# A change to a kernel

A Trainium2 kernel in raw Bass. Each change is traced through the code before it is run; then its result is given, and at the end why.

## The inputs

From the reference program:

~~~python
kernel_name = 'mk_prb_d2_jaxref_r8_0c3c84'
~~~

The reference program's inputs, by name, type and shape:

~~~text
L0_attn_x: float32 [8, 512, 128]
L0_attn_Q: float32 [64, 128, 16]
L0_attn_K: float32 [64, 128, 16]
L0_attn_V: float32 [64, 128, 16]
L0_attn_W: float32 [128, 64, 16]
L0_ffn_router_weight: float32 [32, 128]
L0_ffn_e_score_bias: float32 [32]
L0_ffn_gate_up_proj: float32 [32, 128, 128]
L0_ffn_down_proj: float32 [32, 128, 64]
L0_ffn_shared_gate_w: float32 [128, 128]
L0_ffn_shared_up_w: float32 [128, 128]
L0_ffn_shared_down_w: float32 [128, 128]
L1_attn_norm_w: float32 [128]
L1_attn_Wq: float32 [128, 128]
L1_attn_Wk: float32 [128, 64]
L1_attn_Wv: float32 [128, 64]
L1_attn_Wo: float32 [128, 128]
L1_attn_gate: float32 []
L1_attn_log_temperature: float32 []
L1_ffn_qweights: int32 [6, 128, 128]
L1_ffn_scales: float32 [6, 128, 8]
L1_ffn_biases: float32 [6, 128]
L1_ffn_lora_a: float32 [6, 32, 128]
L1_ffn_lora_b: float32 [6, 128, 32]
L1_ffn_ln_gamma: float32 [3, 128]
L1_ffn_ln_beta: float32 [3, 128]
~~~

## The kernel

This version passes the check below. Parts that the changes do not touch are left out, as marked.

~~~python
from contextlib import ExitStack
import concourse.bass as bass
from concourse import mybir
F32 = mybir.dt.float32
F32R = mybir.dt.float32r
BF16 = mybir.dt.bfloat16
I32 = mybir.dt.int32
U32 = mybir.dt.uint32
ACT = mybir.ActivationFunctionType
ALU = mybir.AluOpType
AX = mybir.AxisListType.X
P = 128
B, T, D = 8, 512, 128
TILES = T // P
H0, DQ = 16, 64
PAIRS = H0 // 2
E, I, TOPK = 32, 64, 6
# ... lines 18 to 20 left out
R, GROUP, NLIN = 32, 16, 6
# ... lines 22 to 32 left out
ROUNDS0 = B * PAIRS
TT = B * TILES
# ... lines 35 to 45 left out
ROUNDS1 = B * 2
# ... lines 47 to 53 left out
class Chain:
    def __init__(self, eng, sem, base):
        self.eng, self.sem, self.base, self.n = eng, sem, base, 0
    def step(self, ins):
        ins.then_inc(self.sem, 1)
        self.n += 1
        self.eng.wait_ge(self.sem, self.base + self.n)
        return self
def build(nc, a, out_dram):
    with ExitStack() as ctx:
        def sb(name, shape, dt=F32):
            return ctx.enter_context(nc.sbuf_tensor(name, shape, dt))
        def sem(name):
            return ctx.enter_context(nc.semaphore(name))
        x_all = sb("x_all", [P, B, TILES, D])
        v_all = sb("v_all", [P, TILES, H0 * DQ])
        with ExitStack() as first:
            wqkv_hi = first.enter_context(nc.sbuf_tensor("wqkv_hi", [P, 3, PAIRS, P], F32R))
            with ExitStack() as raw:
                wqkv_raw = raw.enter_context(nc.sbuf_tensor("wqkv_raw", [P, 3, PAIRS, P], F32))
            wqkv_lo = first.enter_context(nc.sbuf_tensor("wqkv_lo", [P, 3, PAIRS, P], F32R))
        pt1 = sb("pt1", [P, 2, TILES, TILES, P])
        wqkv_rest = sb("wqkv_rest", [P, 2 * 3 * PAIRS * P - 2 * TILES * TILES * P])
        down = sb("down", [P, UNITS, D])
        w_out0 = sb("w_out0", [P, PAIRS, D])
        rw_raw = sb("rw_raw", [P, E])
        rw_hi = sb("rw_hi", [P, E], F32R)
        rw_lo = sb("rw_lo", [P, E], F32R)
        ebias = sb("ebias", [P, E])
        wqkv1 = sb("wqkv1", [P, QKV1])
        norm_w = sb("norm_w", [P, 1])
        wo1 = sb("wo1", [P, D])
        gate1 = sb("gate1", [P, 1])
        temp1 = sb("temp1", [P, 2])
        lin = sb("lin", [P, NLIN, D])
        bias_col = sb("bias_col", [P, NLIN])
        bias_bf = sb("bias_bf", [P, NLIN, D], BF16)
        bias_on = sb("bias_on", [P, P], BF16)
        ln_g = sb("ln_g", [P, BLOCKS])
        ln_b = sb("ln_b", [P, BLOCKS])
        ident = sb("ident", [P, P])
        later0 = sb("later0", [P, P // DQ, P], BF16)
        later1 = sb("later1", [P, P // HD1, P], BF16)
        hide0 = sb("hide0", [P, DQ], BF16)
        hide1 = sb("hide1", [P, HD1], BF16)
        mhalf = sb("mhalf", [P, TT])
        stats = sb("stats", [P, TT, 6])
        mv = sb("mv", [P, TT, 2])
        var = sb("var", [P, TT])
        rstd = sb("rstd", [P, TT])
        xn = sb("xn", [P, TILES, D])
        spread = xn
        xt_hi = sb("xt_hi", [P, 2, T], F32R)
        xt_lo = sb("xt_lo", [P, 2, T], F32R)
        qk_hi = sb("qk_hi", [P, 2, 2, T], F32R)
        qk_lo = sb("qk_lo", [P, 2, 2, T], F32R)
        mneg = sb("mneg", [P, 2 * TILES])
        rsum = sb("rsum", [P, 2, 2 * TILES])
        rinv0 = sb("rinv0", [P, PAIRS * 2 * TILES])
        rinv1 = sb("rinv1", [P, H1 * TILES])
        probs = sb("probs", [P, 2 * HALF])
        rrow = sb("rrow", [P, RROWS, T])
        pt = sb("pt", [P, 2, TILES, TILES, P])
        yt = sb("yt", [P, PAIRS, T])
        rl, rexp, comb = (sb(n, [P, TILES, E]) for n in ("rl", "rexp", "comb"))
        comb_et = rexp[:, :, :].rearrange("p t e -> p (t e)").rearrange("p (e t) -> p t e", t=TILES)
        combt = comb[:, :, :].rearrange("p t e -> p (t e)")
        rinv0_rows = rl[0:PAIRS * 2 * TILES, :, :].rearrange("p t e -> p (t e)")
        corr, left = (sb(n, [P, TILES, E + 2]) for n in ("corr", "left"))
        route_sum = sb("route_sum", [P, 2, TILES])
        crow = sb("crow", [P, CROWS, T])
        sg = sb("sg", [P, 2, T])
        hm = sb("hm", [P, 2, T])
        rsmall = sb("rsmall", [P, 2, TT])
# ... lines 128 to 133 stand in the diff
        with ExitStack() as first:
            gu_hi = first.enter_context(nc.sbuf_tensor("gu_hi", [P, UNITS, 2 * P], F32R))
            with ExitStack() as raw:
                gu_raw = raw.enter_context(nc.sbuf_tensor("gu_raw", [P, UNITS, 2 * P], F32))
            gu_lo = first.enter_context(nc.sbuf_tensor("gu_lo", [P, UNITS, 2 * P], F32R))
        room0 = sb("room0", [P, UNITS * 2 * P])
        room1 = sb("room1", [P, UNITS * 2 * P])
        mv_b = mv[:, :, :].rearrange("p (b t) s -> p b t s", t=TILES)
        rstd_b = rstd[:, :].rearrange("p (b t) -> p b t", t=TILES)
        flat_pt = pt[:, :, :, :, :].rearrange("p h j t q -> p (h j t q)")
        flat_yt = yt[:, :, :].rearrange("p n t -> p (n t)")
        qw = probs[:, 0:NLIN * D].rearrange("p (n d) -> p n d", n=NLIN).bitcast(I32)
        qs, bias_raw = (probs[:, k * NLIN * D:(k + 1) * NLIN * D].rearrange("p (n d) -> p n d", n=NLIN) for k in (1, 2))
        la, lb = (flat_pt[0:R, k * NLIN * D:(k + 1) * NLIN * D].rearrange("p (n d) -> p n d", n=NLIN) for k in (0, 1))
        lora = flat_pt[:, 2 * NLIN * D:3 * NLIN * D]
        room = [v_all[:, :, :].rearrange("p t n -> p (t n)"), room0[:, :], room1[:, :], flat_yt]
        def rows(v):
            return v.rearrange("p (t n) -> p t n", t=TILES)
        xn1 = [rows(room[g][:, 0:T]) for g in range(G)]
        ht = [room[g][:, T:2 * T] for g in range(G)]
        gt = [room[g][:, 2 * T:3 * T] for g in range(G)]
        zn = [rows(room[g][:, 3 * T:4 * T]) for g in range(G)]
        qkv1 = [rows(room[g][:, 4 * T:6 * T]) for g in range(G)]
        kn1 = [rows(room[g][:, 6 * T:7 * T]) for g in range(G)]
        y1t = [room[g][:, 7 * T:8 * T] for g in range(G)]
        QK = (H1 + KV1) * HD1
        sq1 = [rows(room[g][:, 6 * T:6 * T + TILES * QK]) for g in range(G)]
        psum = ctx.enter_context(nc.psum_tensor("psum", [P, 8, 512], F32))
        bank = [psum[:, i, :] for i in range(8)]
        TURN_BANK = [4, 5, 4, 5, 4]
        SUMS = bank[5]
        ACC = bank[7]
        UNIT_BANKS = [bank[0:2], bank[2:4]]
        def qk_banks(n):
            return (bank[4], bank[5]) if n < ROUNDS0 and n % PAIRS == 0 else (bank[6], bank[7])
        def rows1_bank(g):
            return bank[4] if g == G - 1 else bank[7]
        x_loaded = [sem(f"x_loaded{i}") for i in range(B)]
        wqkv_loaded = [sem(f"wqkv_loaded{i}") for i in range(3)]
# ... lines 173 to 178 stand in the diff
        ident_ready = sem("ident_ready")
        mask_ready = sem("mask_ready")
        pool_setup = sem("pool_setup")
        wqkv_hi_ready = sem("wqkv_hi_ready")
        wqkv_lo_ready = sem("wqkv_lo_ready")
        rw_hi_ready = sem("rw_hi_ready")
        rw_lo_ready = sem("rw_lo_ready")
        gu_hi_ready = sem("gu_hi_ready")
        gu_lo_ready = sem("gu_lo_ready")
        act_setup = sem("act_setup")
        lora_done = sem("lora_done")
        lora_taken = sem("lora_taken")
        lin_ready = sem("lin_ready")
        dve_chain = sem("dve_chain")
        var_ready = sem("var_ready")
        rstd_ready = sem("rstd_ready")
        row_ready = sem("row_ready")
        tr_done = sem("tr_done")
        xt_hi_ready = sem("xt_hi_ready")
        xt_lo_ready = sem("xt_lo_ready")
        logits_done = sem("logits_done")
        logits_taken = sem("logits_taken")
        rl_ready = sem("rl_ready")
        rexp_done = sem("rexp_done")
        comb_ready = sem("comb_ready")
        combt_done = sem("combt_done")
        combt_ready = sem("combt_ready")
        combt_stored = sem("combt_stored")
        crow_loaded = [sem(f"crow_loaded{i}") for i in range(CROWS)]
        qk_done = sem("qk_done")
        qk_hi_ready = sem("qk_hi_ready")
        qk_lo_ready = sem("qk_lo_ready")
        v_done = sem("v_done")
        v_taken = sem("v_taken")
        scored = sem("scored")
        max_ready = sem("max_ready")
        exp_done = sem("exp_done")
        rinv_ready = sem("rinv_ready")
        turned = sem("turned")
        pt_ready = sem("pt_ready")
        pt4_ready = sem("pt4_ready")
        spread_ready = sem("spread_ready")
        sums_turned = sem("sums_turned")
        rrow_ready = sem("rrow_ready")
        rinv0_turned = sem("rinv0_turned")
        rinv0_copied = sem("rinv0_copied")
        rinv0_stored = sem("rinv0_stored")
        rrow0_loaded = [sem(f"rrow0_loaded{i}") for i in range(RROWS)]
        y_divided = sem("y_divided")
        y_done = sem("y_done")
        y_ready = sem("y_ready")
        gu_done = sem("gu_done")
        silu_done = sem("silu_done")
        su_done = sem("su_done")
        hm_ready = sem("hm_ready")
        down_done = sem("down_done")
        acc_done = sem("acc_done")
        x1_ready = sem("x1_ready")
        rows_done = sem("rows_done")
        rows_ready = sem("rows_ready")
        x1_var_ready = sem("x1_var_ready")
        x1_rstd_ready = sem("x1_rstd_ready")
        row1_ready, tr1_done, ht_ready, xr_ready = ([sem(f"{n}{g}") for g in range(G)] for n in ("row1_ready", "tr1_done", "ht_ready", "xr_ready"))
        qkv1_done = sem("qkv1_done")
        qkv1_ready = sem("qkv1_ready")
        ss1_ready = sem("ss1_ready")
        rn1_ready = sem("rn1_ready")
        qkn_ready = sem("qkn_ready")
        lin_done = sem("lin_done")
        var1_ready = sem("var1_ready")
        nmr_ready = sem("nmr_ready")
        zn_ready = sem("zn_ready")
        znt_done = sem("znt_done")
        gt_ready = sem("gt_ready")
        f_done = sem("f_done")
        h_ready = sem("h_ready")
        ffn_done = sem("ffn_done")
        ffn_ready = sem("ffn_ready")
        stored = sem("stored")
        sums = nc.dram_tensor("sums", (B, PAIRS, 2, TILES * P), F32).ap()
        weights = nc.dram_tensor("weights", (B, E, TILES * P), F32).ap()
        def max_count(n, c):
            return n * NCH + ([1, 2, 3] if n < ROUNDS0 and n % PAIRS == 0 else [1, 3, 2])[c]
        exp_count = max_count
        def turn_count(n, s):
            return n * TURNS + [1, 2, 5, 4, 3][s]
        def turned_rows(n):
            return pt1 if n >= ROUNDS0 and n % 2 else pt
        block = ctx.enter_context(nc.Block())
# ... lines 268 to 273 stand in the diff
        GU_PIECES = [slice(0, 5), slice(5, 9), slice(9, 13), slice(13, UNITS)]
        WQKV_PIECES = [(slice(0, 2), slice(0, 1)), (slice(2, 3), slice(0, PAIRS)), (slice(0, 2), slice(1, PAIRS))]
        late_loads = [
            (down[:, :, :], a["down"]), (w_out0[:, :, :], a["w_out0"]),
            (wqkv1[:, :], a["wqkv1"]), (norm_w[:, :], a["norm_w"]), (wo1[:, :], a["wo1"]),
            (gate1[:, :], a["gate1"].partition_broadcast(P)), (temp1[:, 0:1], a["temp1"].partition_broadcast(P)),
            (bias_col[:, :], a["bias_col"]), (ln_g[:, :], a["ln_g"]), (ln_b[:, :], a["ln_b"]),
        ]
        W_LOADS = 16 * len(late_loads)
        w1_loads = [(qw, a["qw"]), (la, a["la"]), (lb, a["lb"]), (bias_raw, a["bias_row"].partition_broadcast(P))]
        w1_loads += [(qs[g * GROUP:(g + 1) * GROUP, :, :], a["qs"][g, :, :].partition_broadcast(GROUP)) for g in range(D // GROUP)]
        W1_LOADS = 16 * len(w1_loads)
        @block.sync
        def _(sp):
            def load_x(b):
                sp.dma_start(x_all[:, b, :, :], x_v[b, :, :, :]).then_inc(x_loaded[b], 16)
            wqkv_v = a["wqkv"].rearrange("p (a b n) -> p a b n", a=3, n=P)
            load_x(0)
            for i, (ab, pairs) in enumerate(WQKV_PIECES):
                sp.dma_start(wqkv_raw[:, ab, pairs, :], wqkv_v[:, ab, pairs, :]).then_inc(wqkv_loaded[i], 16)
                if i == 0:
                    sp.dma_start(rw_raw[:, :], a["router"]).then_inc(router_loaded, 16)
                    sp.dma_start(ebias[:, :], a["ebias"].partition_broadcast(P)).then_inc(router_loaded, 16)
# ... lines 297 to 304 stand in the diff
                sp.wait_ge(combt_stored, 16 * (b + 1))
            def spread_weights(b, u):
                m = b * (UNITS - 1) + u - 1
                if m >= CROWS:
                    sp.wait_ge(hm_ready, m - CROWS + 1)
                for h in range(2):
                    sp.dma_start(crow[h * I:(h + 1) * I, m % CROWS, :],
                                 weights[b, 2 * (u - 1) + h, :].partition_broadcast(I)).then_inc(crow_loaded[m % CROWS], 16)
            def store_sums(b):
                sp.wait_ge(rinv0_copied, b + 1)
                sp.dma_start(sums[b, :, :, :].rearrange("p h (t q) -> (p h t) q", q=P), rinv0_rows).then_inc(rinv0_stored, 16)
            def spread_sums0(b, p):
                n = b * PAIRS + p
                if n >= RROWS:
                    sp.wait_ge(y_divided, n - RROWS + 1)
                for h in range(2):
                    sp.dma_start(rrow[h * DQ:(h + 1) * DQ, p % RROWS, :], sums[b, p, h, :].partition_broadcast(DQ)).then_inc(rrow0_loaded[p % RROWS], 16)
            for b in range(B):
                store_weights(b)
                for u in range(1, 1 + CROWS):
                    spread_weights(b, u)
                store_sums(b)
                spread_weights(b, 1 + CROWS)
                sp.wait_ge(rinv0_stored, 16 * (b + 1))
                for p in range(RROWS):
                    spread_sums0(b, p)
                for u in range(2, UNITS):
                    if u + CROWS < UNITS:
                        spread_weights(b, u + CROWS)
                    if RROWS <= u - SUMS_AFTER + RROWS < PAIRS:
                        spread_sums0(b, u - SUMS_AFTER + RROWS)
                    if b == 0:
                        sp.wait_ge(y_done, PAIRS)
# ... lines 338 to 346 stand in the diff
            pool.memset(mhalf[:, :], -0.5).then_inc(pool_setup, 1)
            setup.n += 1
            setup.step(pool.memset(ident[:, :], 0.0))
            pool.affine_select(out=ident[:, :], in_=ident[:, :], compare_op=ALU.not_equal, fill=1.0, base=0,
                               pattern=[[-1, P]], channel_multiplier=1).then_inc(ident_ready, 1)
            def inv_sqrt0(b):
                s = slice(b * TILES, (b + 1) * TILES)
                pool.wait_ge(var_ready, b + 1)
                pool.tensor_tensor(rstd[:, s], var[:, s], mhalf[:, s], ALU.pow).then_inc(rstd_ready, 1)
            def causal_pieces(later, hide, k):
                for h in range(P // k):
                    rows_h = slice(h * k, (h + 1) * k)
                    setup.step(pool.affine_select(out=later[rows_h, :, :], in_=later[rows_h, :, :], compare_op=ALU.is_ge, fill=1.0,
                                                  base=0, pattern=[[-k, P // k], [1, P]], channel_multiplier=-1))
                    setup.step(pool.affine_select(out=hide[rows_h, :], in_=hide[rows_h, :], compare_op=ALU.not_equal, fill=NEG,
                                                  base=0, pattern=[[-1, k]], channel_multiplier=1))
            setup.step(pool.memset(later0[:, :, :], 0.0))
            setup.step(pool.memset(hide0[:, :], 0.0))
# ... lines 365 to 370 stand in the diff
                    pool.wait_ge(sums_turned, n)
                heads = rinv1[:, :].rearrange("p (h t) -> p t h", h=H1)
                pool.tensor_copy(spread[:, :, :].rearrange("p t (h m) -> p t h m", h=H1),
                                 heads.unsqueeze(3).to_broadcast([P, TILES, H1, HD1])).then_inc(spread_ready, 1)
            def divide_batch(b):
                for p in range(PAIRS):
                    n = b * PAIRS + p
                    pool.wait_ge(rrow0_loaded[n % RROWS], 32 * (n // RROWS + 1))
                    pool.wait_ge(y_ready, n + 1)
                    pool.tensor_tensor(yt[:, p, :], yt[:, p, :], rrow[:, p % RROWS, :], ALU.mult).then_inc(y_divided, 1)
            def split_gu(k):
# ... lines 382 to 387 stand in the diff
                setup.step(pool.memset(bias_on[:, :], 0.0))
                for part in range(3):
                    setup.step(pool.memset(bias_on[32 * part:32 * part + 1, :], 1.0))
                setup.step(pool.memset(later1[:, :, :], 0.0))
                setup.step(pool.memset(hide1[:, :], 0.0))
                causal_pieces(later1, hide1, HD1)
                pool.wait_ge(w1_loaded, W1_LOADS)
                for part in range(3):
                    rest = slice(32 * part, 32 * part + 32) if part else slice(0, P)
                    for k in range(part):
                        if k:
                            setup.step(pool.tensor_copy(bias_bf[rest, :, :], bias_raw[rest, :, :]))
                        setup.step(pool.tensor_tensor(bias_raw[rest, :, :], bias_raw[rest, :, :], bias_bf[rest, :, :], ALU.subtract))
                    setup.step(pool.tensor_copy(bias_bf[rest, :, :], bias_raw[rest, :, :]))
                setup.step(pool.tensor_copy(lin[:, :, :], qw))
                setup.step(pool.tensor_scalar(lin[:, :, :], lin[:, :, :], 1.0 / 7.5, -1.0, ALU.mult, ALU.add))
                setup.step(pool.tensor_tensor(lin[:, :, :], lin[:, :, :], qs, ALU.mult))
                pool.wait_ge(lora_taken, 2)
                pool.tensor_tensor(lin[:, :, :].rearrange("p i o -> p (i o)"), lin[:, :, :].rearrange("p i o -> p (i o)"), lora,
                                   ALU.add).then_inc(lin_ready, 1)
            def inv_sqrt1(b):
                s = slice(b * TILES, (b + 1) * TILES)
                pool.wait_ge(x1_var_ready, b + 1)
                setup.step(pool.tensor_tensor(rstd[:, s], var[:, s], mhalf[:, s], ALU.pow))
                pool.tensor_tensor(nmr[:, s], nmean[:, s], rstd[:, s], ALU.mult)
                setup.step(pool.tensor_tensor(rsmall[:, 1, s], rstd[:, s], rstd[:, s], ALU.mult))
                setup.step(pool.tensor_tensor(rsmall[:, 1, s], rsmall[:, 1, s], mv[:, s, 1], ALU.mult))
                setup.step(pool.tensor_scalar(rsmall[:, 1, s], rsmall[:, 1, s], EPS_RMS, None, ALU.add))
                pool.tensor_tensor(rsmall[:, 0, s], rsmall[:, 1, s], mhalf[:, s], ALU.pow).then_inc(x1_rstd_ready, 1)
            for b in range(B):
                if b < B - 1:
                    inv_sqrt0(b + 1)
                divide_batch(b)
                if b == 0:
                    second_layer_weights()
# ... lines 423 to 428 stand in the diff
                    s = slice((n0 + g) * TILES, (n0 + g + 1) * TILES)
                    pool.wait_ge(var1_ready, (q * BLOCKS + k) * G + g + 1)
                    setup.step(pool.tensor_tensor(rstd[:, s], var[:, s], mhalf[:, s], ALU.pow))
                    pool.tensor_tensor(nmr[:, s], nmean[:, s], rstd[:, s], ALU.mult).then_inc(nmr_ready, 1)
                def add_rows1(g):
                    pool.wait_ge(tr1_done[g], q + 1)
                    pool.tensor_tensor(xn1[g], xn1[g], x_all[:, n0 + g, :, :], ALU.add).then_inc(xr_ready[g], 1)
                def inv_norms(g, half):
                    c = slice(half * TILES // 2 * (H1 + KV1), (half + 1) * TILES // 2 * (H1 + KV1))
                    pool.wait_ge(ss1_ready, n0 + g + 1)
                    pool.tensor_tensor(rn1[:, g, c], ss1[:, g, c], mhalf[:, 0:TILES // 2 * (H1 + KV1)], ALU.pow).then_inc(rn1_ready, 1)
                def norm_qk(g):
                    pool.wait_ge(rn1_ready, 2 * (n0 + g) + 2)
                    rn = rn1[:, g, :].rearrange("p (t h) -> p t h", t=TILES)
                    setup.step(pool.tensor_tensor(rn[:, :, 0:H1], rn[:, :, 0:H1], temp1[:, 1:2].unsqueeze(1).to_broadcast([P, TILES, H1]), ALU.mult))
                    qv = qkv1[g][:, :, 0:H1 * HD1].rearrange("p t (h d) -> p t h d", d=HD1)
                    kv = qkv1[g][:, :, H1 * HD1:QK].rearrange("p t (h d) -> p t h d", d=HD1)
                    pool.tensor_tensor(qv, qv, rn[:, :, 0:H1].unsqueeze(3).to_broadcast([P, TILES, H1, HD1]), ALU.mult)
                    kn_v = kn1[g].rearrange("p t (h r d) -> p t h r d", r=H1 // KV1, d=HD1)
                    for r in range(H1 // KV1):
                        last = pool.tensor_tensor(kn_v[:, :, :, r, :], kv,
                                                  rn[:, :, H1:H1 + KV1].unsqueeze(3).to_broadcast([P, TILES, KV1, HD1]), ALU.mult)
                    last.then_inc(qkn_ready, 1)
                add_rows1(1)
                add_rows1(2)
                inv_sqrt(0, 0)
                inv_sqrt(0, 1)
                inv_sqrt(0, 2)
                inv_norms(0, 0)
                inv_sqrt(0, 3)
                inv_norms(0, 1)
                add_rows1(3)
                inv_sqrt(1, 0)
                norm_qk(0)
                inv_sqrt(1, 1)
                add_rows1(0)
                inv_sqrt(1, 2)
                inv_sqrt(1, 3)
                inv_norms(1, 0)
                inv_sqrt(2, 0)
                inv_sqrt(2, 1)
                inv_norms(1, 1)
                inv_sqrt(2, 2)
                inv_sqrt(2, 3)
                norm_qk(1)
                for g in range(2, G):
                    inv_norms(g, 0)
                    inv_norms(g, 1)
                    norm_qk(g)
                for g in range(G):
                    spread_sums1(n0 + g)
# ... lines 480 to 485 stand in the diff
                act.activation(table_out[:, :], mhalf[:, 0:1], func)
            act.wait_ge(pool_setup, 1)
            load_table(ACT.Exp)
            for i, (ab, pairs) in enumerate(WQKV_PIECES):
                act.wait_ge(wqkv_loaded[i], 16)
                act.activation(wqkv_hi[:, ab, pairs, :], wqkv_raw[:, ab, pairs, :], ACT.Copy).then_inc(wqkv_hi_ready, 1)
                if i == 0:
                    act.wait_ge(router_loaded, 32)
                    act.activation(rw_hi[:, :], rw_raw[:, :], ACT.Copy).then_inc(rw_hi_ready, 1)
                    act.wait_ge(tr_done, 1)
                    act.activation(xt_hi[:, 0, :], bank[4], ACT.Copy).then_inc(xt_hi_ready, 1)
            def split_gu(k):
                u = GU_PIECES[k]
                act.wait_ge(gu_loaded, 16)
                act.activation(gu_hi[:, u, :], gu_raw[:, u, :], ACT.Copy).then_inc(gu_hi_ready, 1)
            def second_layer_weights():
                act.wait_ge(w_loaded, W_LOADS)
                act.activation(wqkv1[:, :], wqkv1[:, :], ACT.Copy, scale=norm_w[:, 0:1])
                act.activation(wo1[:, :], wo1[:, :], ACT.Copy, scale=gate1[:, 0:1]).then_inc(act_setup, 1)
                act.wait_ge(lora_done, 1)
                act.activation(lora[:, 0:512], bank[4], ACT.Copy).then_inc(lora_taken, 1)
                act.activation(lora[:, 512:NLIN * D], bank[5][:, 0:NLIN * D - 512], ACT.Copy).then_inc(lora_taken, 1)
            def router_exps(b):
                act.wait_ge(rl_ready, b + 1)
                act.activation(rexp[:, :, :], rl[:, :, :], ACT.Exp).then_inc(rexp_done, 1)
            def copy_xt(b):
                act.wait_ge(tr_done, b + 1)
                act.activation(xt_hi[:, b % 2, :], bank[4], ACT.Copy).then_inc(xt_hi_ready, 1)
            def exps(rnd, c):
                act.wait_ge(max_ready, max_count(rnd, c))
                for t in CHUNKS[c]:
                    for h in range(2):
                        w, o, s = P * (t + 1), SCORE_COL[t], slice(h * TILES + t, h * TILES + t + 1)
                        last = act.activation(probs[:, h * HALF + PROB[t]:h * HALF + PROB[t] + w], bank[SCORE_BANK[c] + h][:, o:o + w],
                                              ACT.Exp, bias=mneg[:, s], accum_out=rsum[:, rnd % 2, s])
                last.then_inc(exp_done, 1)
            def take_values(b, fills):
                for f in fills:
                    t, half = f // VHALVES, f % VHALVES
                    act.wait_ge(v_done, b * FILLS + f + 1)
                    act.activation(v_all[:, t, half * 512:(half + 1) * 512], bank[4 + f % 2], ACT.Copy).then_inc(v_taken, 1)
            def round_q(n, scale):
                act.wait_ge(qk_done, n * 2 + 1)
                act.activation(qk_hi[:, n % 2, 0, :], qk_banks(n)[0], ACT.Copy, scale=scale).then_inc(qk_hi_ready, 1)
            def round_k(n):
                act.wait_ge(qk_done, n * 2 + 2)
                act.activation(qk_hi[:, n % 2, 1, :], qk_banks(n)[1], ACT.Copy).then_inc(qk_hi_ready, 1)
            def take_tile1(rnd):
                act.wait_ge(turned, turn_count(rnd, 4))
                act.activation(turned_rows(rnd)[:, :, 0:2, 1, :], bank[TURN_BANK[4]].rearrange("p (h j q) -> p h j q", h=2, q=P), ACT.Copy).then_inc(pt4_ready, 1)
            def take_sums1(n):
                act.wait_ge(sums_turned, n + 1)
                act.wait_ge(y_divided, ROUNDS0 + n)
                act.activation(rrow[:, 0, :], SUMS, ACT.Copy).then_inc(rrow_ready, 1)
            def take_sums0(b):
                act.wait_ge(rinv0_turned, b + 1)
                act.activation(rinv0_rows, SUMS[0:PAIRS * 2 * TILES, 0:P], ACT.Copy).then_inc(rinv0_copied, 1)
            def copy_y(n):
                act.wait_ge(y_done, n + 1)
                act.activation(yt[:, n % PAIRS, :], bank[6], ACT.Copy).then_inc(y_ready, 1)
            def silu(n, u):
                act.wait_ge(gu_done, n + 1)
                if u >= 3:
                    act.wait_ge(hm_ready, n // UNITS * (UNITS - 1) + u - 2)
                act.activation(sg[:, u % 2, :], UNIT_BANKS[u % 2][0], ACT.Silu).then_inc(silu_done, 1)
            def copy_combt(b):
                act.wait_ge(combt_done, b + 1)
                act.activation(combt, bank[7][:, 0:P], ACT.Copy).then_inc(combt_ready, 1)
            def first_layer(b):
                router_exps(b)
                if b == 1:
# ... lines 557 to 583 left out
                for u in range(UNITS):
                    silu(b * UNITS + u, u)
                    if b == B - 1 and u == ROWS_AFTER:
# ... lines 587 to 591 left out
                    if b < B - 1:
# ... lines 593 to 601 left out
            def norm_rows1(n0, g):
                act.wait_ge(x1_rstd_ready, n0 + g + 1)
                for t in range(TILES):
                    k = (n0 + g) * TILES + t
                    last = act.activation(xn1[g][:, t, :], x_all[:, n0 + g, t, :], ACT.Identity, scale=rstd[:, k:k + 1], bias=nmr[:, k:k + 1])
# ... lines 607 to 610 left out
            for b in range(B):
                first_layer(b)
            act.wait_ge(gu_done, B * UNITS)
# ... lines 614 to 616 left out
            for q in range(GROUPS):
# ... lines 618 to 631 left out
                    for t in range(TILES):
                        c = (n0 + g) * TILES + t
                        last = act.activation(zn[g][:, t, :], rows(bank[g])[:, t, :], ACT.Identity, scale=rstd[:, c:c + 1], bias=nmr[:, c:c + 1])
                    last.then_inc(zn_ready, 1)
                def gelu(k, g):
                    act.wait_ge(znt_done, (q * BLOCKS + k) * G + g + 1)
                    act.activation(gt[g], bank[4 + g % 2], ACT.Gelu, scale=ln_g[:, k:k + 1], bias=ln_b[:, k:k + 1]).then_inc(gt_ready, 1)
                take_ht(0)
                take_ht(2)
                take_ht(1)
                take_qkv1(0)
                norm(0, 0)
                take_ht(3)
                norm(0, 1)
                gelu(0, 0)
                norm(0, 2)
                gelu(0, 1)
                take_qkv1(1)
                norm(0, 3)
                gelu(0, 2)
                take_qkv1(2)
                gelu(0, 3)
                norm(1, 0)
                take_qkv1(3)
                gelu(1, 0)
                norm(1, 1)
                gelu(1, 1)
                round_q(ROUNDS0 + n0, 1.0)
                norm(1, 2)
                norm(1, 3)
                gelu(1, 2)
                gelu(1, 3)
                round_k(ROUNDS0 + n0)
                norm(2, 0)
                norm(2, 1)
                gelu(2, 0)
                gelu(2, 1)
                norm(2, 2)
                norm(2, 3)
                gelu(2, 2)
                gelu(2, 3)
                load_table(ACT.Exp)
                def copy_y1(g):
                    act.wait_ge(y_done, ROUNDS0 + n0 + g + 1)
                    act.activation(y1t[g], bank[6], ACT.Copy).then_inc(y_ready, 1)
                for r in range(2 * G + 1):
                    n, g, first = ROUNDS0 + n0 * 2 + r, r // 2, r % 2 == 0
                    if r == 0:
                        exps(n, 0)
                    if first and g + 1 < G:
                        round_q(ROUNDS0 + n0 + g + 1, 1.0)
                    if r:
                        take_tile1(n - 1)
                    if 0 < r < 2 * G:
                        exps(n, 0)
                    if first and g + 1 < G:
                        round_k(ROUNDS0 + n0 + g + 1)
                    if r < 2 * G:
                        exps(n, 2)
                    if first and g:
                        take_sums1(n0 + g - 1)
                        copy_y1(g - 1)
                    if r < 2 * G:
                        exps(n, 1)
                    if q + 1 < GROUPS and r >= 2 * G - 1:
                        act.wait_ge(rows_ready, n0 + r - 2 * G + 2)
                        norm_rows1(n0 + G, r - 2 * G + 1)
                if q + 1 < GROUPS:
                    act.wait_ge(rows_ready, n0 + G - 1)
                    norm_rows1(n0 + G, G - 2)
                load_table(ACT.Gelu)
        @block.vector
# ... lines 704 to 710 stand in the diff
            def variances0(b):
                s = slice(b * TILES, (b + 1) * TILES)
                for t in range(TILES):
                    last = dve.bn_aggr(mv[:, b * TILES + t, :], stats[:, b * TILES + t, :])
                chain.step(last)
                dve.tensor_scalar(var[:, s], mv[:, s, 1], EPS, None, ALU.add).then_inc(var_ready, 1)
            def norm_rows(b, dst):
                dve.wait_ge(rstd_ready, b + 1)
                for t in range(TILES):
                    last = dve.tensor_scalar(dst[:, t, :], x_all[:, b, t, :], mv_b[:, b, t, 0:1], rstd_b[:, b, t:t + 1],
                                             ALU.subtract, ALU.mult)
                last.then_inc(row_ready, 1)
            def split_xt(b):
                dve.wait_ge(xt_hi_ready, b + 1)
                dve.tensor_tensor(xt_lo[:, b % 2, :], bank[4], xt_hi[:, b % 2, :].bitcast(F32), ALU.subtract).then_inc(xt_lo_ready, 1)
            def split_wqkv(i):
                ab, pairs = WQKV_PIECES[i]
                dve.wait_ge(wqkv_hi_ready, i + 1)
                dve.tensor_tensor(wqkv_lo[:, ab, pairs, :], wqkv_raw[:, ab, pairs, :], wqkv_hi[:, ab, pairs, :].bitcast(F32),
                                  ALU.subtract).then_inc(wqkv_lo_ready, 1)
            def over_experts(v):
                return v.unsqueeze(2).to_broadcast([P, TILES, E])
            sm, ri = route_sum[:, 0, :], route_sum[:, 1, :]
            chosen = corr[:, :, 0:E]
            def take_logits(b):
                lg = bank[5][:, 0:TILES * E].rearrange("p (t e) -> p t e", e=E)
                dve.wait_ge(logits_done, b + 1)
                chain.step(dve.tensor_reduce(sm, lg, AX, ALU.max, negate=True))
                if b:
                    dve.wait_ge(rinv0_stored, 16 * b)
                dve.tensor_tensor(rl[:, :, :], lg, over_experts(sm), ALU.add).then_inc(rl_ready, 1)
            def route_probabilities(b):
                dve.wait_ge(rexp_done, b + 1)
                chain.step(dve.tensor_reduce(sm, rexp[:, :, :], AX, ALU.add))
                chain.step(dve.reciprocal(ri, sm))
                chain.step(dve.tensor_tensor(rl[:, :, :], rexp[:, :, :], over_experts(ri), ALU.mult))
                chain.step(dve.tensor_tensor(chosen, rl[:, :, :], ebias[:, :].unsqueeze(1).to_broadcast([P, TILES, E]), ALU.add))
            def route_top():
                for t in range(TILES):
                    last = dve.max(top8[:, t, :], corr[:, t, 0:E])
                chain.step(last)
                chain.step(dve.memset(top8[:, :, TOPK:8], GONE))
            def route_mark():
                dve.wait_ge(mask_ready, 1)
                for t in range(TILES):
                    last = dve.match_replace(left[:, t, :], top8[:, t, :], corr[:, t, :], TAKEN)
                chain.step(last)
            def route_weights(b):
                if b:
                    dve.wait_ge(combt_stored, 16 * b)
                chain.step(dve.tensor_tensor(comb[:, :, :], left[:, :, 0:E], chosen, ALU.not_equal))
                chain.step(dve.tensor_tensor(comb[:, :, :], comb[:, :, :], rl[:, :, :], ALU.mult))
                chain.step(dve.tensor_reduce(sm, comb[:, :, :], AX, ALU.add))
                chain.step(dve.tensor_scalar(sm, sm, NORM_MIN, None, ALU.max))
            def route_divide():
                chain.step(dve.reciprocal(ri, sm))
                dve.tensor_tensor(comb_et, comb[:, :, :], over_experts(ri), ALU.mult).then_inc(comb_ready, 1)
            def route(b, p):
                if p == 1:
                    route_probabilities(b)
                if p == 2:
                    route_top()
                if p == 3:
                    route_mark()
                if p == 4:
                    route_weights(b)
                if p == 5:
                    route_divide()
                if p == 6 and b < B - 1:
                    stats0(b + 1)
                if p == 7 and b < B - 1:
                    variances0(b + 1)
# ... lines 783 to 832 left out
            def add_rows(b):
                dve.wait_ge(acc_done, b + 1)
                x = x_all[:, b, :, :].rearrange("p t d -> p (t d)")
# ... lines 836 to 839 left out
            def first_layer(b):
# ... lines 841 to 864 left out
                for u in range(UNITS):
# ... lines 866 to 870 left out
                    if b < B - 1:
                        if u == NORM_AFTER:
                            norm_rows(b + 1, xn)
                    if b and u == STATS1_AFTER:
                        row_stats(b - 1, x_all[:, b - 1, :, :], x1_var_ready)
                    if b < B - 1:
# ... lines 877 to 893 left out
            def norm_rows1(n0, g):
                dve.wait_ge(x1_rstd_ready, n0 + g + 1)
                for t in range(TILES):
                    k = (n0 + g) * TILES + t
                    last = dve.tensor_scalar(xn1[g][:, t, :], x_all[:, n0 + g, t, :], mv[:, k, 0:1], rstd[:, k:k + 1], ALU.subtract, ALU.mult)
                last.then_inc(row1_ready[g], 1)
            for b in range(B):
                first_layer(b)
            dve.wait_ge(acc_done, B)
            norm_rows1(0, G - 1)
            add_rows(B - 1)
            dve.wait_ge(x1_ready, B)
            row_stats(B - 1, x_all[:, B - 1, :, :], x1_var_ready)
            for q in range(GROUPS):
# ... lines 908 to 924 left out
                if q:
                    dve.wait_ge(x1_var_ready, B)
                stats1(0, 0)
                if q:
                    last_rows()
                    dve.wait_ge(rows_ready, n0)
# ... lines 931 to 961 left out
                def add_attention(g, n0=n0):
                    dve.wait_ge(rows_done, n0 + g + 1)
                    dve.tensor_tensor(x_all[:, n0 + g, :, :].rearrange("p t d -> p (t d)"), rows1_bank(g), xn1[g].rearrange("p t d -> p (t d)"),
                                      ALU.add).then_inc(rows_ready, 1)
# ... lines 966 to 990 left out
        def _(pe):
# ... lines 992 to 1064 left out
            def weigh_values(Y, rnd, heads, m):
                pe.wait_ge(pt4_ready, rnd + 1)
                pe.wait_ge(pt_ready, (rnd + 1) * (TURNS - 1))
                for k in range(TILES):
                    first = max(k, 1)
                    for i, (rows_t, v) in enumerate(heads):
                        c = i * m
                        last = mm(Y[c:c + m, first * P:T], v(k), rows_t[:, k, first:TILES, :].rearrange("p t q -> p (t q)"),
# ... lines 1073 to 1176 left out
            def units(b):
# ... lines 1178 to 1188 left out
                for u in range(2, UNITS):
                    project_unit(b, u)
                    if b < B - 1:
# ... lines 1192 to 1216 left out
            for b in range(B):
# ... lines 1218 to 1225 left out
            unit_down(B - 1, UNITS - 2)
            unit_down(B - 1, UNITS - 1)
# ... lines 1228 to 1233 left out
            for q in range(GROUPS):
# ... lines 1235 to 1247 left out
                def project_qkv(g):
# ... lines 1249 to 1251 left out
                    elif q == 0:
                        pe.wait_ge(y_ready, ROUNDS0)
                        pe.wait_ge(x1_ready, B)
# ... lines 1255 to 1267 left out
                def turn_norm(k, g):
# ... lines 1269 to 1273 left out
                    elif q:
                        pe.wait_ge(rows_ready, n0)
# ... lines 1276 to 1352 left out
                for r in range(2 * G + 1):
# ... lines 1354 to 1366 left out
                    if first and 0 < g < G - 1:
                        if g > 1:
                            pe.wait_ge(rows_ready, n0 + g - 1)
# ... lines 1370 to 1391 left out
def kernel(**inputs):
# ... lines 1393 to 1401 left out
    shared = _np.concatenate([g["L0_ffn_shared_gate_w"], g["L0_ffn_shared_up_w"]], 0).T.reshape(D, 1, 2 * P)
    dn = g["L0_ffn_down_proj"].transpose(0, 2, 1).reshape(E // 2, P, D).transpose(1, 0, 2)
    shared_dn = g["L0_ffn_shared_down_w"].T.reshape(P, 1, D)
    lay = {
# ... lines 1406 to 1408 left out
        "router": g["L0_ffn_router_weight"].T,
# ... lines 1410 to 1421 left out
        "bias_col": g["L1_ffn_biases"].T,
        "bias_row": g["L1_ffn_biases"],
        "ln_g": g["L1_ffn_ln_gamma"].T,
        "ln_b": g["L1_ffn_ln_beta"].T,
# ... lines 1426 to 1432 left out
    out = nc.dram_tensor("out_rows", (B, T, D), F32, kind="ExternalOutput").ap()
# ... lines 1434 to 1436 left out
~~~

## The check

Each version is built for the chip and then run in the instruction-level simulator with its race detector on. The run must end, and the outputs must be finite and agree with the reference within bounds. A version can fail by a data race, a semaphore race, a deadlock, NaN or inf, wrong values, a read of memory that it has not written, or a refusal by the build. The simulator fills memory that was never written with NaN and refuses most reads of bytes that still belong to an earlier tile.

## Change 1, to the kernel above

~~~diff
--- before.py
+++ after.py
@@ -128,6 +128,7 @@
         top8 = sb("top8", [P, TILES, 8])
         table_out = sb("table_out", [P, 1])
         nmean = sb("nmean", [P, TT])
+        row_of = sb("row_of", [P, TT], I32)
         nmr = sb("nmr", [P, TT])
         ss1 = sb("ss1", [P, G, TILES * (H1 + KV1)])
         rn1 = sb("rn1", [P, G, TILES * (H1 + KV1)])
@@ -173,6 +174,7 @@
         router_loaded = sem("router_loaded")
         gu_loaded = sem("gu_loaded")
         w1_room = sem("w1_room")
+        rows_listed = sem("rows_listed")
         w1_loaded = sem("w1_loaded")
         w1_taken = sem("w1_taken")
         w_loaded = sem("w_loaded")
@@ -268,6 +270,7 @@
         x_v = a["x"].rearrange("b (t p) d -> b p t d", p=P)
         out_v = out_dram.rearrange("b (t p) d -> b p t d", p=P)
         GROUPS = B // G
+        GATHERED = 3
         NORM_AFTER, STATS1_AFTER, ROWS_AFTER, LOGITS_AFTER, QK_AFTER, V_AFTER = 1, 3, 5, 7, 9, 12
         SUMS_AFTER = 6
         LORA_AFTER = 11
@@ -297,8 +300,13 @@
             sp.dma_start(gu_raw[:, :, :], a["gu"]).then_inc(gu_loaded, 16)
             for dst, src in late_loads:
                 sp.dma_start(dst, src).then_inc(w_loaded, 16)
-            for b in range(1, B):
-                load_x(b)
+            sp.wait_ge(rows_listed, 1)
+            x_flat = a["x"].rearrange("b (t p) d -> (b t) p d", p=P)
+            for b in range(GATHERED + 1, B):
+                for t in range(TILES):
+                    k = b * TILES + t
+                    r = sp.value_load(row_of[0:1, k:k + 1], min_val=0, max_val=B * T - P)
+                    sp.dma_start(x_all[:, b, t, :], a["x"].rearrange("b t d -> (b t) d")[bass.ds(r, P), :]).then_inc(x_loaded[b], 16)
             def store_weights(b):
                 sp.wait_ge(combt_ready, b + 1)
                 sp.dma_start(weights[b, :, :].rearrange("e (t q) -> (e t) q", q=P), combt).then_inc(combt_stored, 16)
@@ -338,9 +346,10 @@
                         for dst, src in w1_loads[2 * (u - 2):2 * (u - 1)]:
                             sp.dma_start(dst, src).then_inc(w1_loaded, 16)
             for b in range(B):
-                sp.wait_ge(rows_ready, b + 1)
-                sp.dma_start(out_v[b, :, :, :], x_all[:, b, :, :]).then_inc(stored, 16)
-            sp.wait_ge(stored, 16 * B)
+                if b % 2:
+                    sp.wait_ge(rows_ready, b + 1)
+                    sp.dma_start(out_v[b, :, :, :], x_all[:, b, :, :]).then_inc(stored, 16)
+            sp.wait_ge(stored, 16 * B // 2 + 16 * TILES * B // 2)
         @block.gpsimd
         def _(pool):
             setup = Chain(pool, pool_setup, 0)
@@ -365,6 +374,7 @@
             inv_sqrt0(0)
             causal_pieces(later0, hide0, DQ)
             pool.memset(corr[:, :, E:E + 2], GONE).then_inc(mask_ready, 1)
+            pool.iota(row_of[:, :], [[P, TT]], base=0, channel_multiplier=1).then_inc(rows_listed, 1)
             def spread_sums1(n):
                 pool.wait_ge(rinv_ready, ROUNDS0 + 2 * n + 2)
                 if n:
@@ -382,6 +392,12 @@
                 u = GU_PIECES[k]
                 pool.wait_ge(gu_hi_ready, k + 1)
                 pool.tensor_tensor(gu_lo[:, u, :], gu_raw[:, u, :], gu_hi[:, u, :].bitcast(F32), ALU.subtract).then_inc(gu_lo_ready, 1)
+            pool.wait_ge(rows_listed, 1)
+            for b in range(1, GATHERED + 1):
+                for t in range(TILES):
+                    k = b * TILES + t
+                    pool.indirect_dma_start(x_all[:, b, t, :], None, a["x"].rearrange("b t d -> (b t) d"),
+                                            bass.IndirectOffsetOnAxis(row_of[:, k:k + 1], 0)).then_inc(x_loaded[b], 16)
             for k in range(len(GU_PIECES)):
                 split_gu(k)
             def second_layer_weights():
@@ -423,6 +439,12 @@
                 else:
                     inv_sqrt1(b - 1)
             inv_sqrt1(B - 1)
+            def store_rows(b):
+                pool.wait_ge(rows_ready, b + 1)
+                for t in range(TILES):
+                    k = b * TILES + t
+                    pool.indirect_dma_start(out_dram.rearrange("b t d -> (b t) d"), bass.IndirectOffsetOnAxis(row_of[:, k:k + 1], 0),
+                                            x_all[:, b, t, :], None).then_inc(stored, 16)
             for q in range(GROUPS):
                 n0 = q * G
                 def inv_sqrt(k, g):
@@ -480,6 +502,10 @@
                     pool.wait_ge(rrow_ready, n0 + g + 1)
                     pool.wait_ge(y_ready, ROUNDS0 + n0 + g + 1)
                     pool.tensor_tensor(y1t[g], y1t[g], rrow[:, 0, :], ALU.mult).then_inc(y_divided, 1)
+                    if g == 1:
+                        store_rows(n0)
+                    if g == 3:
+                        store_rows(n0 + 2)
         @block.scalar
         def _(act):
             def load_table(func):
@@ -704,7 +730,7 @@
         def _(dve):
             chain = Chain(dve, dve_chain, 0)
             def stats0(b):
-                dve.wait_ge(x_loaded[b], 16)
+                dve.wait_ge(x_loaded[b], 16 * TILES if b else 16)
                 for t in range(TILES):
                     last = dve.bn_stats(stats[:, b * TILES + t, :], x_all[:, b, t, :])
                 chain.step(last)
~~~

### Trace

1. Hunks in order.
- A new SBUF tensor `row_of` [P, TT] I32 (32 columns, 128 bytes per partition).
- A new semaphore `rows_listed`.
- `GATHERED = 3`.
- sync: the loop `load_x(b)` for b = 1..7 becomes a wait on `rows_listed` and, for b = 4..7, four tile loads each at an address read by `value_load`, onto `x_loaded[b]`.
- sync tail: only odd b are stored; the final wait on `stored` changes.
- gpsimd: an `iota` into `row_of`; indirect gathers for b = 1..3 onto `x_loaded[b]`; a new `store_rows`, called after g = 1 and g = 3.
- vector: `stats0` waits for `16 * TILES if b else 16`.

2. Index values. `pool.iota(row_of[:, :], [[P, TT]], base=0, channel_multiplier=1)` gives row_of[p, k] = 128k + p. Batch b, tile t, partition p is flat row 512b + 128t + p. With k = 4b + t that is 128k + p. For k = 4 (b=1, t=0), partition 0 holds 512; for k = 31, partition 127 holds 4095, the last row. Both views, of `a["x"]` and of `out_dram`, flatten "b t d -> (b t) d" to 4096 rows of 128, so the gathers stay in bounds and the layout equals `x_v`.

3. The sync loads. `sp.value_load(row_of[0:1, k:k + 1], ..., max_val=B * T - P)` reads partition 0: k = 16 gives 2048, k = 23 gives 2944, k = 31 gives 3968. The bound is 4096 - 128 = 3968, so the last load just meets it. `bass.ds(r, P)` covers 128 rows of 128, matching `x_all[:, b, t, :]`. The value is held as a returned value, used at once, and not a register rewritten by hand. `x_flat` is unused, and its split of dim 1 is well formed. Sixteen such loads occur; whether registers run out is not shown.

4. Who writes `row_of` before it is read? The iota alone, with `.then_inc(rows_listed, 1)`. sync has `sp.wait_ge(rows_listed, 1)` before its first value_load. gpsimd has its own `pool.wait_ge(rows_listed, 1)` before the gathers, so descriptor generation does not rest on program order. That matters because the Trainium skill's GPSIMD page says consecutive Pool instructions are not a barrier between cores. The stores come later on the same queue. Nobody rewrites `row_of`.

5. Can the new sync wait close a cycle? The iota follows `inv_sqrt0(0)`, which needs `var_ready` 1, hence `x_loaded[0]` at 16. `load_x(0)` is the first sync instruction. The wqkv, router, gu and late_loads loads are also issued before the wait. Gathers stand before `split_gu(0)` and wait on nothing else.

6. Counts on `x_loaded`. b = 0: one DMA, 16, wait 16. b = 1..3: four gathers, 64, wait 64. b = 4..7: four sync loads, 64, wait 64. Several DMAs in flight share one semaphore, which the DMA page warns about for intermediate values; here the only printed wait is for the whole sum, so no partial fill can meet it. Each semaphore is fed from one queue. Other readers of x_all follow stats through `var_ready`, `rstd_ready` or later. The left-out PE and vector lines cannot be checked for another wait, though an older threshold of 16 would need to be there to matter.

7. Counts on `stored`. `16 * B // 2 + 16 * TILES * B // 2` is 64 + 256 = 320. Odd batches 1, 3, 5, 7: 4 x 16 = 64. Even batches: `store_rows(n0)` and `store_rows(n0 + 2)` for n0 = 0 and 4 give 0, 2, 4, 6, that is 16 scatters, 256. The room list has four entries for range(G), so G = 4 and g = 3 is reached. 320 is the total, so only completion of all of them meets it.

8. Does `store_rows(n0)` after g = 1 block gpsimd for ever? It waits for `rows_ready` n0 + 1, meaning the vector add of g = 0. That needs `rows_done` for g = 0, which needs y_divided of g = 0, already given. Could it need gpsimd's g = 2 step? That step's `spread_sums1` waits for `rinv_ready` of rounds r = 4 and 5. On PE, `if g > 1: pe.wait_ge(rows_ready, n0 + g - 1)` stands at r = 4, g = 2, and asks for exactly n0 + 1. So rows_ready n0 + 1 must already arrive before PE goes past r = 4, while the products of g = 2 are consumed only after round 5. The early wait adds no edge backward.

9. `store_rows(n0 + 2)` after g = 3 waits for n0 + 3. All four y_divided increments precede it. For q = 0 the scalar engine has `act.wait_ge(rows_ready, n0 + G - 1)`, also n0 + 3, before its q + 1 `take_ht`, so that add cannot hang on scalar work of q + 1. gpsimd's q + 1 work begins at `add_rows1(1)`, which waits for `tr1_done`; the add of g = 2 reads rows1_bank(2) and old xn1, neither made there. `last_rows()` sits after `stats1(0, 0)` of q + 1, so a third add hidden there would already stall scalar; only g = 3's can lie there. The vector lines in between are left out. For q = 1 the wait is 7 of 8, and nothing follows on gpsimd.

10. Races on the stores. The even batch is read after `rows_ready` b + 1, incremented by the vector engine's `add_attention` in batch order, and x_all[b] has no later printed writer. Odd batches keep the old wait. In DRAM the scatters and the sync stores name disjoint rows, and indices are unique within each DMA, as the DMA page demands. Should the detector treat a scatter as touching all of `out_dram`, unordered stores would be reported; no printed line says it does.

11. Legality. Indirect DMA is issued from gpsimd, where the Trainium skill's DMA page places it. Both sides are F32, offsets are [128, 1] int32, the SBUF side is [128, 128]. The iota is on gpsimd in SBUF. The argument order (out, out_offset, in, in_offset) fits both uses. `row_of` grows 128 bytes; the total cannot be formed since CROWS and RROWS are left out. The rooms are large and overlaid, so a small refusal risk stays.

12. Chain counts. The iota increments `rows_listed`, not `pool_setup`, so `setup.n` remains consistent with later `setup.step` waits. The act wait at pool_setup 1 is unaffected.

13. Weighing: indices, counts and waits agree. The riskiest new access is the scatter of x_all by `store_rows`, closed by `pool.wait_ge(rows_ready, b + 1)`. What remains is how scatters are judged by the race detector, and space. The forecast is that the version passes.

Verdict before the run: it passes the check (chance of passing: 75 in 100).

### Result

The version failed with a data race.

~~~text
RaceCondition: Serialization hazard (Pool instruction with Q7 core 2 reading SBUF partitions 32-47 then Pool instruction with Q7 core 0 reading SBUF partitions 32-47): the earlier instruction completes at semaphore $102 >= 64 and engine Pool has only waited for $102 >= 0 when the current instruction issues; two Q7 cores both reading, or both writing, the same 16 SBUF partitions at the same time can corrupt data and hang the Pool engine (seen on trn2 hardware). Make the Pool engine wait for the earlier instruction's completion before it issues the current one.
Earlier instruction:
I-1003 :  PL DMACopy out=[dt.float32@x_all_set+1408:[[4096, 128], [1, 128]]] in=[dt.float32@in_x_set:[[128, 4096], [1, 128]], dt.int32@row_of_set+11:[[32, 128], [1, 1]], R[Pool_last_index_1001]] queue=qPoolDynamic mode=Copy oob_is_err=True cce_op=AluOpType.bypass single_packet=False ant_dge_precooked=False  update:S[x_loaded2]+=16
Current instruction:
I-1070 :  PL TensorScalarAffineSelect out=[dt.bfloat16@later1_set+16384:[[512, 32], [1, 512]]] in=[R[Pool_val_1065353216_1071], dt.bfloat16@later1_set+16384:[[512, 32], [1, 512]]] base=0 pattern=[[-32, 4], [1, 128]] channel_multiplier=-1 compare_op=AluOpType.is_ge fill_value=nan  update:S[pool_setup]++1
~~~

## Trying a fix

I-1003 is the gather with `row_of` column 11, so b = 2, t = 3; it brings $102, its `x_loaded[2]`, to 64. Its core 2 reads offsets in partitions 32-47. I-1070 starts at `later1` element 16384 = 32 x 512: `causal_pieces(later1, hide1, HD1)`, h = 1. Cores there count from partition 32, so core 0 reads the same partitions. The added gathers set this off: Pool reaches `second_layer_weights()` without waiting for them. `inv_sqrt0(1)` covers only b = 1, through `var_ready`; b = 3 is equally open. Pool must wait for every gather before that function's reads at partitions 32 and up; its head covers the `hide1` and `bias_bf` slices too. Pool instructions printed after `store_rows` start at partition 0, so cores keep their partitions.

~~~diff
--- before.py
+++ after.py
@@ -402,4 +402,6 @@
                 split_gu(k)
             def second_layer_weights():
+                for i in range(1, GATHERED + 1):
+                    pool.wait_ge(x_loaded[i], 16 * TILES)
                 setup.step(pool.memset(bias_on[:, :], 0.0))
                 for part in range(3):
~~~

Each of `x_loaded[1]` to `x_loaded[3]` gets exactly 64 from four gathers, so the three waits close the hazard for all twelve. The gathers need only `rows_listed`, already waited for, so no cycle arises, and no space is added. The main risk is a second fault hidden behind this one: the message prints a gather's input as all 4096 rows, and scatters judged likewise over `out_dram` would collide with each other and with sync's stores. Chance of passing: 70 in 100.

The patched version stopped with an error in the simulator.

~~~text
RuntimeError: Attempt to update semaphore #216 stored but it's being used by a software dma
~~~

### A second try, on top of the first

The run no longer reports the core hazard of the first try; a fault that it hid now shows, and this message does not bear on that cause. `stored` (#216) is incremented by two kinds of DMA: Pool's scatters in `store_rows`, generated in software, and sync's stores of odd b, which are hardware DMAs. The changed scatter line ending `.then_inc(stored, 16)` set this off. Batch 0 is scattered first, so sync's store of b = 1 likely met a semaphore that the software DMA held. The total 64 + 256 = 320 is right, but one semaphore cannot take both kinds. The scatters need their own: sync then waits for 4 x 16 on `stored` and 16 x 16 on the new one. Each `x_loaded` is already fed by one queue, Pool for b = 1..3 and sync otherwise.

~~~diff
--- before.py
+++ after.py
@@ -258,4 +258,5 @@
         ffn_ready = sem("ffn_ready")
         stored = sem("stored")
+        scattered = sem("scattered")
         sums = nc.dram_tensor("sums", (B, PAIRS, 2, TILES * P), F32).ap()
         weights = nc.dram_tensor("weights", (B, E, TILES * P), F32).ap()
@@ -350,5 +351,6 @@
                     sp.wait_ge(rows_ready, b + 1)
                     sp.dma_start(out_v[b, :, :, :], x_all[:, b, :, :]).then_inc(stored, 16)
-            sp.wait_ge(stored, 16 * B // 2 + 16 * TILES * B // 2)
+            sp.wait_ge(stored, 16 * B // 2)
+            sp.wait_ge(scattered, 16 * TILES * B // 2)
         @block.gpsimd
         def _(pool):
@@ -447,5 +449,5 @@
                     k = b * TILES + t
                     pool.indirect_dma_start(out_dram.rearrange("b t d -> (b t) d"), bass.IndirectOffsetOnAxis(row_of[:, k:k + 1], 0),
-                                            x_all[:, b, t, :], None).then_inc(stored, 16)
+                                            x_all[:, b, t, :], None).then_inc(scattered, 16)
             for q in range(GROUPS):
                 n0 = q * G
~~~

With `scattered` only Pool's software DMAs touch one semaphore and only sync's stores the other, so the refusal cannot recur. The counts are 256 and 64, each the whole total, and sync still ends only after every store. One more semaphore stays within 256 if numbering near #216 is typical. The remaining risk is a race report between scatters and stores over `out_dram`, should a scatter be judged as writing all rows. Chance of passing: 78 in 100.

The patched version passed the check.

The run confirms that the three waits and the separate semaphore pass together; the waits alone only led to the second fault, the semaphore alone was never run, and the patched version was not run on a chip. The patch cures both faults and keeps every gather and scatter. It gives up overlap between the gathers of b = 2 and 3 and `second_layer_weights()`. The feared race over `out_dram` was not reported.

## Why change 1 failed

The rule comes from the first message: two Q7 cores that both read, or both write, the same 16 SBUF partitions at once can corrupt data and hang Pool. Cores are counted from the operand's start partition, so a shifted operand moves the core map. Before the change no printed Pool line issued a DMA, and the shifted `affine_select` calls ran through `setup.step`, each waiting for its own completion; that wait does not cover a gather's.

The second rule comes from the second message: a semaphore that a software DMA is using is not to be updated from elsewhere. The message does not name the updater; apart from Pool's scatters, the only printed updaters of `stored` are sync's hardware DMAs. Before the change only sync's stores incremented `stored`. The message shows that the simulator refuses the update; it does not say what a chip would do.

The first hazard is real on a chip: the message says it was seen on trn2 hardware.

The trace in hindsight. Step 4 is true in what it says but stopped short. It cited the warning that consecutive Pool instructions are not a barrier between Q7 cores, but applied it only to the iota and the reads of `row_of`. Step 5 noted that the gathers stand before `split_gu(0)` and looked only for a cycle. Step 6 found `x_loaded` sound because the printed wait takes the whole sum, but that wait is the vector engine's; Pool itself had none.

Listing Pool's next instructions, with the start partition of each operand, would have led past `split_gu` to the shifted slices of `second_layer_weights`.

Step 6 also asked whether each `x_loaded` semaphore is fed from one queue. Step 7 added up `stored` rightly, 64 + 256 = 320, but did not put that question to it, though its own sum has sync's stores and Pool's scatters as separate terms.

Step 13 named the scatter as the riskiest access, but for its read of `x_all`; the fault there was its semaphore. Its claims that the waits agree, and that only the judging of scatters and space remained open, were false, and so was the forecast built on them.

To carry over. When a change adds indirect DMAs on Pool, follow the Pool queue to each later compute instruction whose operand starts at another partition, so that a different core reads (or writes) 16 partitions that a core of the DMA also reads (or writes). Check that Pool has waited for the DMA's completion before it, directly or through another engine's semaphore, as `inv_sqrt0(1)` does for b = 1. Check too that nothing else, such as a hardware DMA from sync, updates a semaphore that Pool's software DMAs are using.
